# A change to a kernel

A Trainium2 kernel in raw Bass. Each change is traced through the code before it is run; then its result is given, and at the end why.

## The inputs

From the reference program:

~~~python
kernel_name = 'mk_vit_tower_d1_tok_img1024_r4_d382f7'
~~~

The reference program's inputs, by name, type and shape:

~~~text
x: float32 [16, 3, 96, 96]
L0_tok_W: float32 [256, 768]
L0_tok_b: float32 [256]
L0_attn_ln1_w: float32 [256]
L0_attn_ln1_b: float32 [256]
L0_attn_ln2_w: float32 [256]
L0_attn_ln2_b: float32 [256]
L0_attn_att_tmk: float32 [1, 1, 256]
L0_attn_att_tmv: float32 [1, 1, 256]
L0_attn_att_tmr: float32 [1, 1, 256]
L0_attn_time_decay: float32 [256]
L0_attn_time_first: float32 [256]
L0_attn_Wk: float32 [256, 256]
L0_attn_Wv: float32 [256, 256]
L0_attn_Wr: float32 [256, 256]
L0_attn_Wo: float32 [256, 256]
L0_attn_ffn_tmk: float32 [1, 1, 256]
L0_attn_ffn_tmr: float32 [1, 1, 256]
L0_attn_Wkey: float32 [1024, 256]
L0_attn_Wrec: float32 [256, 256]
L0_attn_Wval: float32 [256, 1024]
L0_ffn_w_gate: float32 [768, 256]
L0_ffn_w_up: float32 [768, 256]
L0_ffn_w_down: float32 [256, 768]
~~~

## The kernel

This version passes the check below. Parts that the changes do not touch are left out, as marked.

~~~python
import concourse.bass as bass
from concourse import mybir
from contextlib import ExitStack
P = 128
D = 256
FB = D // P
IMGS, TOK = 16, 36
NT = IMGS * TOK
PATCH = 3 * 16 * 16
PK = PATCH // P
WARM = 5
WARM2 = 10
WARM4, WARM5 = 8, 14
PIECES = 3
CH = 2
CI = IMGS // CH
CT = NT // CH
TP = TOK + 1
PW = CI * TP
HK = 1024 // P
FF = 768
FK = FF // P
QB = 32
NQB = FF * D // P // QB
LN_EPS = 1e-5
NEG = -1e38
RND = 1.5 * 2.0 ** 23
WTOP = 1024.0
QMAX = 32767.0
TINY = 1e-12
VECS = ["L0_tok_b", "L0_attn_ln1_w", "L0_attn_ln1_b", "L0_attn_ln2_w", "L0_attn_ln2_b", "L0_attn_att_tmk",
        "L0_attn_att_tmv", "L0_attn_att_tmr", "L0_attn_time_decay", "L0_attn_time_first", "L0_attn_ffn_tmk",
        "L0_attn_ffn_tmr"]
def build(nc, patches_d, vecs_d, wtok_d, wk_d, wv_d, wr_d, wo_d, wrec_d, wkey_d, wval_d, wgate_d, wup_d,
# ... lines 35 to 37 left out
    ALU = mybir.AluOpType
    ACT = mybir.ActivationFunctionType
    AX = mybir.AxisListType
    ctx = ExitStack()
    with ctx:
        def sb(name, *shape, dtype=fp32):
            return ctx.enter_context(nc.sbuf_tensor(name, list(shape), dtype))
        def sem(name):
            return ctx.enter_context(nc.semaphore(name))
# ... lines 47 to 73 left out
        dev = sb("dev", P, FB, NT)
        sq = sb("sq", P, FB, NT)
        lnr = sb("lnr", P, CH, 2, CT)
# ... lines 77 to 80 left out
        PT = FB * IMGS * TP
        arena = sb("arena", P, 12 * PT)
        def padded(i, n=1):
            return arena[:, i * PT:(i + n) * PT].rearrange("p (b i t) -> p b i t", i=IMGS, t=TP)
# ... lines 85 to 90 left out
        def plain(i):
            return arena[:, i * PT:i * PT + FB * NT].rearrange("p (b t) -> p b t", t=NT)
# ... lines 93 to 96 left out
        tmp = sb("tmp", P, FB, NT)
        def big(i):
            return arena[:, i * FK * NT:(i + 1) * FK * NT].rearrange("p (k t) -> p k t", t=NT)
        gate, up, sig = big(0), big(1), big(2)
        def half(t, n, dtype):
            w = FK * NT // 2
            return t[:, n * w:(n + 1) * w].bitcast(dtype).rearrange("p (k t) -> p k t", t=NT)
        gate_q, sig_q = half(arena, 6, int16), half(arena, 7, uint16)
        up_q, silu_q = half(front, 0, int16), half(front, 1, int16)
        prod_q, prod_hi, prod_lo = half(arena, 6, int16), half(arena, 7, fp16), half(arena, 0, fp16)
# ... lines 107 to 109 left out
        mx = sb("mx", P, 5, FK)
# ... lines 111 to 114 left out
        fac = sb("fac", P, 5)
# ... lines 116 to 118 left out
        ps = ctx.enter_context(nc.psum_tensor("ps", [P, 8, 512], fp32))
# ... lines 120 to 128 left out
        wt_done, wt_hi_ready, wt_lo_ready = sem("wt_done"), sem("wt_hi_ready"), sem("wt_lo_ready")
        (tok_done, mean_done, var_done, k_done, v_done, r_done, o_done, rec_done, key_done, val_done) = (
            sem(n) for n in ("tok_done", "mean_done", "var_done", "k_done", "v_done", "r_done", "o_done",
                             "rec_done", "key_done", "val_done"))
        gate_done, up_done, down_done = sem("gate_done"), sem("up_done"), sem("down_done")
        h_ready, dev_ready, sq_ready, ln_ready, rstd_ready = (
            sem(n) for n in ("h_ready", "dev_ready", "sq_ready", "ln_ready", "rstd_ready"))
        norm_ready, x0_ready, hn_ready, dm_ready, mix_ready = (
            sem(n) for n in ("norm_ready", "x0_ready", "hn_ready", "dm_ready", "mix_ready"))
# ... lines 138 to 146 left out
        x1_ready, hx_ready, relu_ready, hid_ready = (
            sem(n) for n in ("x1_ready", "hx_ready", "relu_ready", "hid_ready"))
        soft_ready, logsig_ready, recsig_ready, gated_ready, h2_ready = (
            sem(n) for n in ("soft_ready", "logsig_ready", "recsig_ready", "gated_ready", "h2_ready"))
        mx_ready, mx1_ready, mxt_done, top_ready, topb_done, scale_step, scale_ready = (
            sem(n) for n in ("mx_ready", "mx1_ready", "mxt_done", "top_ready", "topb_done", "scale_step",
                             "scale_ready"))
        mxsilu_ready = sem("mxsilu_ready")
        xq_ready, xhi_ready, xlo_ready = sem("xq_ready"), sem("xhi_ready"), sem("xlo_ready")
        gate_ready, up_ready = sem("gate_ready"), sem("up_ready")
        gq_ready, sig_ready, sigq_ready, silu_ready = (
            sem(n) for n in ("gq_ready", "sig_ready", "sigq_ready", "silu_ready"))
        tq_ready, uq_ready, prod_ready, oq_ready, ohi_ready, olo_ready, out_sc_ready, out_ready = (
            sem(n) for n in ("tq_ready", "uq_ready", "prod_ready", "oq_ready", "ohi_ready", "olo_ready",
                             "out_sc_ready", "out_ready"))
        def cols(t, c):
            return t[:, :, c * CT:(c + 1) * CT]
        def imgs(t, c, b=None):
            t = cols(t, c) if b is None else t[:, b, c * CT:(c + 1) * CT]
            return t.rearrange("p b (i t) -> p b i t" if b is None else "p (i t) -> p i t", t=TOK)
        def now(t, c, b=None):
            s = slice(c * CI, (c + 1) * CI)
            return t[:, :, s, 1:TP] if b is None else t[:, b, s, 1:TP]
        def before(t, c, b=None):
            s = slice(c * CI, (c + 1) * CI)
            return t[:, :, s, 0:TOK] if b is None else t[:, b, s, 0:TOK]
        def run(t, c, b):
            return t[:, b, c * CI:(c + 1) * CI, :].rearrange("p i t -> p (i t)")
        def bank(n, count=1):
            return ps[:, n, 0:CT] if count == 1 else ps[:, n:n + count, 0:CT]
        def bank_imgs(n):
            return ps[:, n:n + 2, 0:CT].rearrange("p b (i t) -> p b i t", t=TOK)
        def twice(ap):
            return ap.unsqueeze(1).to_broadcast([P, FB, CT])
        TOKB, MEAN1, VAR1 = (0, 2), (4, 5), (6, 7)
        KB, VB, RB = (0, 6), (2, 0), (4, 2)
        WTB = (0, 1, 0, 1, 0, 1, 0, 1, 2)
        OB, MEAN2, VAR2, RECB, KEYB, VALB = (4, 0), (6, 0), (7, 1), (4, 0), (2, 3), (6, 4)
        MEAN3, VAR3 = (6, 2), (7, 3)
        MEAN, VAR = (MEAN1, MEAN2, MEAN3), (VAR1, VAR2, VAR3)
        MXT, TOPB = 6, 7
        block = ctx.enter_context(nc.Block())
        @block.sync
        def _(sp):
            for j in range(PIECES):
                s = slice(j * PK // PIECES, (j + 1) * PK // PIECES)
                sp.dma_start(wtok[:, s, :], wtok_d[:, s, :]).then_inc(dma["in_wtok%d" % j], 16)
                sp.dma_start(patches[:, 0, s, :], patches_d[:, 0, s, :]).then_inc(dma["in_patch0_%d" % j], 16)
            sp.dma_start(patches[:, 1, :, :], patches_d[:, 1, :, :]).then_inc(dma["in_patch1"], 16)
            sp.dma_start(wk[:, :, :], wk_d).then_inc(dma["in_wk"], 16)
            sp.dma_start(wv[:, :, :], wv_d).then_inc(dma["in_wv"], 16)
            sp.dma_start(wr[:, :, :], wr_d).then_inc(dma["in_wr"], 16)
            sp.dma_start(wo[:, :, :], wo_d).then_inc(dma["in_wo"], 16)
            sp.dma_start(wrec[:, :, :], wrec_d).then_inc(dma["in_wrec"], 16)
            sp.dma_start(wkey[:, :, :], wkey_d).then_inc(dma["in_wkey"], 16)
            sp.dma_start(wval[:, :, :], wval_d).then_inc(dma["in_wval"], 16)
            for i, w in enumerate((wgate_d, wup_d, wdown_d)):
                sp.dma_start(ffn_raw[:, i, :], w).then_inc(dma["in_ffn%d" % i], 16)
            for c in range(CH):
                for m in range(FB):
                    sp.wait_ge(out_ready, FB * c + m + 1)
                    sp.dma_start(out_d[:, m, c * CT:(c + 1) * CT], x0[:, m, c * CT:(c + 1) * CT])\
                        .then_inc(dma["stored"], 16)
            sp.wait_ge(dma["stored"], 16 * CH * FB)
        @block.gpsimd
        def _(pool):
# ... lines 213 to 226 left out
            def divide(i):
                w3 = ffn_raw[:, i, :].rearrange("p (n q) -> p n q", q=QB)
                pool.wait_ge(binv_ready, i + 1)
                pool.tensor_tensor(w3, w3, binv[:, i, :].unsqueeze(2).to_broadcast([P, NQB, QB]),
                                   ALU.mult).then_inc(wdiv_ready, 1)
            def rescale(i):
                w3 = ffn_raw[:, i, :].rearrange("p (n q) -> p n q", q=QB)
                pool.wait_ge(wround_ready, i + 1)
                pool.wait_ge(brel_ready, i + 1)
                pool.tensor_tensor(w3, w3, bmax[:, i, :].unsqueeze(2).to_broadcast([P, NQB, QB]),
                                   ALU.mult).then_inc(wq_ready, 1)
            def bonus(c):
                pool.wait_ge(exp23_ready, c + 1)
                pool.wait_ge(v_ready, c + 1)
                pool.tensor_tensor(imgs(tmp, c), now(ex[3], c), imgs(v, c), ALU.mult).then_inc(n2_ready, 1)
            def outer_norm(c):
                pool.wait_ge(rstd_ready, c + 1)
                pool.tensor_tensor(cols(x0, c), cols(dev, c), twice(lnr[:, c, 0, :]), ALU.mult)\
                    .then_inc(x0_ready, 1)
            def bring(c):
                pool.wait_ge(exp01_ready, c + 1)
                pool.wait_ge(v_ready, c + 1)
                pool.tensor_tensor(now(ev, c), now(ex[1], c), imgs(v, c), ALU.mult).then_inc(ev_ready, 1)
            def numerator(c):
                pool.wait_ge(n2_ready, c + 1)
                pool.wait_ge(part_ready, 2 * c + 2)
                pool.tensor_tensor(cols(num, c), cols(num, c), cols(tmp, c), ALU.add).then_inc(num_ready, 1)
            outer_norm(0)
            outer_norm(1)
            bring(0)
            bonus(0)
            numerator(0)
            bring(1)
            bonus(1)
            numerator(1)
            def hx(c):
                pool.wait_ge(x1_ready, c + 1)
                pool.tensor_tensor(cols(h, c), cols(h, c), cols(x0, c), ALU.add).then_inc(hx_ready, 1)
            def squares(c):
                for m in range(HK):
                    pool.wait_ge(relu_ready, HK * c + m + 1)
                    t = hidden[:, m, c * CT:(c + 1) * CT]
                    pool.tensor_tensor(t, t, t, ALU.mult).then_inc(hid_ready, 1)
            hx(0)
            divide(0)
            divide(1)
            rescale(0)
            squares(0)
            rescale(1)
            hx(1)
            divide(2)
            rescale(2)
            squares(1)
            for m in range(FK):
                pool.wait_ge(sig_ready, m + 1)
                pool.tensor_scalar(sig_q[:, m, :], sig[:, m, :], 65536.0, 0.0, ALU.mult, ALU.add)\
                    .then_inc(sigq_ready, 1)
        @block.scalar
        def _(act):
            act.dma_start(vecs[:, :, :], vecs_d).then_inc(dma["in_vecs"], 16)
            act.preload_act_table_set("natural_log_exp_and_others")
            act.wait_ge(dma["in_vecs"], 16)
            act.activation(wneg[:, :], decay, ACT.Exp).then_inc(wneg_ready, 1)
            act.wait_ge(const_ready, 4)
            def embed(c, b):
                act.wait_ge(tok_done, FB * c + b + 1)
                act.activation(h[:, b, c * CT:(c + 1) * CT], bank(TOKB[c] + b), ACT.Identity,
                               bias=tok_b[:, b:b + 1]).then_inc(h_ready, 1)
            def square(n, c):
                act.wait_ge(dev_ready, CH * n + c + 1)
                act.activation(cols(sq, c), cols(dev, c), ACT.Square).then_inc(sq_ready, 1)
            def rstd(n, c):
                act.wait_ge(var_done, CH * n + c + 1)
                t = lnr[:, c, 0, :]
                act.activation(t, bank(VAR[n][c]), ACT.Ln, bias=eps1[:, :]).then_inc(ln_ready, 1)
                if n == 0:
                    act.activation(lnr[:, c, 1, :], bank(VAR[n][c]), ACT.Ln, bias=eps2[:, :],
                                   scale=1.0 + LN_EPS).then_inc(ln_ready, 1)
                    t = lnr[:, c, :, :]
                    act.wait_ge(ln_ready, 2 * (c + 1))
                else:
                    act.wait_ge(ln_ready, 2 * CH + CH * (n - 1) + c + 1)
                act.activation(t, t, ACT.Exp, scale=-0.5).then_inc(rstd_ready, 1)
            def key_out(c):
                act.wait_ge(k_done, c + 1)
                act.activation(now(kp, c), bank_imgs(KB[c]), ACT.Copy).then_inc(kp_ready, 1)
            def value_out(c):
                act.wait_ge(v_done, c + 1)
                act.activation(cols(v, c), bank(VB[c], 2), ACT.Copy).then_inc(v_ready, 1)
            def receptance_out(c):
                act.wait_ge(r_done, c + 1)
                act.activation(cols(ea, c), bank(RB[c], 2), ACT.Abs).then_inc(abs_ready, 1)
                act.wait_ge(abs_ready, c + 1)
                act.activation(cols(ea, c), cols(ea, c), ACT.Exp, scale=-1.0).then_inc(ea_ready, 1)
                act.activation(cols(z, c), bank(RB[c], 2), ACT.Copy).then_inc(z_ready, 1)
            def exps01(c):
                act.wait_ge(arg01_ready, c + 1)
                act.activation(now(ex01, c), now(ex01, c), ACT.Exp).then_inc(exp01_ready, 1)
            def exps23(c):
                act.wait_ge(diff_ready, FB * (c + 1))
                act.activation(now(ex[2], c), now(ex[3], c), ACT.Relu).then_inc(arg2_ready, 1)
                act.wait_ge(arg2_ready, c + 1)
                act.activation(now(ex[3], c), now(ex[3], c), ACT.Relu, scale=-1.0).then_inc(arg3_ready, 1)
                act.wait_ge(arg3_ready, c + 1)
                act.activation(now(ex23, c), now(ex23, c), ACT.Exp, scale=-1.0).then_inc(exp23_ready, 1)
            def lnden(c):
                act.wait_ge(scaled_ready, c + 1)
                act.activation(cols(den, c), cols(den, c), ACT.Ln).then_inc(lnden_ready, 1)
            def quot(c):
                act.wait_ge(logq_ready, c + 1)
                act.activation(cols(den, c), cols(den, c), ACT.Exp).then_inc(quot_ready, 1)
            def weights_out(g0, g1):
                flat = ffn_hi[:, :, :].rearrange("p a b -> p (a b)")
                for g in range(g0, g1):
                    act.wait_ge(wt_done, g + 1)
                    act.activation(flat[:, g * 512:(g + 1) * 512], ps[:, WTB[g], :], ACT.Copy)\
                        .then_inc(wt_hi_ready, 1)
            def soft(c):
                act.wait_ge(rec_done, c + 1)
                act.wait_ge(logq_ready, c + 1)
                act.wait_ge(scaled_ready, c + 1)
                act.activation(cols(z, c), bank(RECB[c], 2), ACT.Copy).then_inc(z_ready, 1)
                act.activation(cols(ea, c), bank(RECB[c], 2), ACT.Abs).then_inc(abs_ready, 1)
                act.wait_ge(abs_ready, CH + c + 1)
                act.activation(cols(ea, c), cols(ea, c), ACT.Exp, scale=-1.0).then_inc(ea_ready, 1)
                act.wait_ge(ea_ready, CH + c + 1)
                act.activation(cols(ea, c), cols(ea, c), ACT.Ln, bias=1.0).then_inc(soft_ready, 1)
            def recsig(c):
                act.wait_ge(logsig_ready, c + 1)
                act.activation(cols(ea, c), cols(ea, c), ACT.Exp).then_inc(recsig_ready, 1)
            def relu(c, m):
                act.wait_ge(key_done, HK * c + m + 1)
                if c == 0 and m == 0:
                    act.wait_ge(tok_done, FB * CH)
                act.activation(hidden[:, m, c * CT:(c + 1) * CT], bank(KEYB[m % 2]), ACT.Relu)\
                    .then_inc(relu_ready, 1)
            embed(0, 0)
            embed(0, 1)
            square(0, 0)
            embed(1, 0)
            rstd(0, 0)
            embed(1, 1)
            square(0, 1)
            key_out(0)
            rstd(0, 1)
            value_out(0)
            exps01(0)
            exps23(0)
            receptance_out(0)
            lnden(0)
            quot(0)
            key_out(1)
            value_out(1)
            exps01(1)
            receptance_out(1)
            exps23(1)
            square(1, 0)
            rstd(1, 0)
            lnden(1)
            quot(1)
            soft(0)
            for m in range(4):
                relu(0, m)
            square(1, 1)
            recsig(0)
            relu(0, 4)
            relu(0, 5)
            rstd(1, 1)
            relu(0, 6)
            relu(0, 7)
            soft(1)
# ... lines 398 to 412 left out
            act.preload_act_table_set("sigmoid_and_others")
            def evacuate(dst, i, done, ready, m):
                for c in range(CH):
                    act.wait_ge(done, CH * m + c + 1)
                    act.activation(dst[:, m, c * CT:(c + 1) * CT], bank((CH * m + c) % 6), ACT.Copy,
                                   scale=wrow[:, i, m:m + 1]).then_inc(ready, 1)
            def to_int(dst, src, i, m, ready):
                act.activation(dst[:, m, :], src[:, m, :], ACT.Copy, scale=fac[:, i:i + 1]).then_inc(ready, 1)
            act.wait_ge(wrow_ready, 3 * 2)
            for m in range(FK):
                evacuate(gate, 0, gate_done, gate_ready, m)
            act.wait_ge(scale_ready, 2)
            for m in range(FK):
                to_int(gate_q, gate, 1, m, gq_ready)
                evacuate(up, 1, up_done, up_ready, m)
                act.wait_ge(gq_ready, m + 1)
                act.activation(sig[:, m, :], gate_q[:, m, :], ACT.Sigmoid, scale=sc[:, 1:2])\
                    .then_inc(sig_ready, 1)
            act.wait_ge(scale_ready, 3)
            for m in range(FK):
                to_int(up_q, up, 2, m, uq_ready)
            act.wait_ge(scale_ready, 4)
            for m in range(FK):
                to_int(silu_q, sig, 3, m, tq_ready)
            weights_out(6, 9)
            act.wait_ge(scale_ready, 5)
            for m in range(FK):
                to_int(prod_q, up, 4, m, oq_ready)
        @block.vector
        def _(dve):
            def round_weights(i):
                dve.wait_ge(dma["in_ffn%d" % i], 16)
                w3 = ffn_raw[:, i, :].rearrange("p (n q) -> p n q", q=QB)
                dve.tensor_reduce(bmax[:, i, :], w3, AX.X, ALU.max, apply_absolute_value=True)\
                    .then_inc(bmax_ready, 1)
                dve.wait_ge(bmax_ready, i + 1)
                dve.tensor_scalar(bmax[:, i, :], bmax[:, i, :], 1.0 / 7.0, TINY, ALU.mult, ALU.max)\
                    .then_inc(bscale_ready, 1)
                dve.wait_ge(bscale_ready, i + 1)
                dve.reciprocal(binv[:, i, :], bmax[:, i, :]).then_inc(binv_ready, 1)
            def row_scales(i):
                blocks = FK if i < 2 else FB
                s3 = bmax[:, i, :].rearrange("p (m n) -> p m n", m=blocks)
                dve.tensor_reduce(wrow[:, i, 0:blocks], s3, AX.X, ALU.max).then_inc(wrow_ready, 1)
                dve.wait_ge(wrow_ready, 2 * i + 1)
                dve.reciprocal(wrinv[:, i, 0:blocks], wrow[:, i, 0:blocks]).then_inc(wrinv_ready, 1)
# ... lines 459 to 462 left out
                dve.tensor_scalar(wrow[:, i, 0:blocks], wrow[:, i, 0:blocks], 1.0 / WTOP, None, ALU.mult)\
                    .then_inc(wrow_ready, 1)
            def weights_low(g0, g1):
                flat, low = (t[:, :, :].rearrange("p a b -> p (a b)") for t in (ffn_hi, ffn_lo))
                for g in range(g0, g1):
                    s = slice(g * 512, (g + 1) * 512)
                    dve.wait_ge(wt_hi_ready, g + 1)
                    dve.tensor_tensor(low[:, s], ps[:, WTB[g], :], flat[:, s], ALU.subtract)\
                        .then_inc(wt_lo_ready, 1)
            def round_weights2(i):
                dve.wait_ge(wdiv_ready, i + 1)
                dve.tensor_scalar(ffn_raw[:, i, :], ffn_raw[:, i, :], RND, RND, ALU.add, ALU.subtract)\
                    .then_inc(wround_ready, 1)
            def deviation(n, c):
                src = x0 if n == 1 else h
                dve.wait_ge(mean_done, CH * n + c + 1)
                dve.tensor_tensor(cols(dev, c), cols(src, c), twice(bank(MEAN[n][c])), ALU.subtract)\
                    .then_inc(dev_ready, 1)
            def normalise(n, c):
                dve.wait_ge(rstd_ready, CH * n + c + 1)
                dst = tmp if n == 0 else dev
                dve.tensor_tensor(cols(dst, c), cols(dev, c), twice(lnr[:, c, 1 if n == 0 else 0, :]), ALU.mult)\
                    .then_inc(norm_ready, 1)
            def affine(n, c):
                dve.wait_ge(norm_ready, CH * n + c + 1)
                for b in range(FB):
                    w, o = ((ln1_w, ln1_b), (ln2_w, ln2_b))[n]
                    dve.tensor_scalar(now(hn, c, b), imgs(tmp if n == 0 else dev, c, b), w[:, b:b + 1], o[:, b:b + 1],
                                      ALU.mult, ALU.add).then_inc(hn_ready, 1)
            def shift(n, c):
                dve.wait_ge(hn_ready, FB * (CH * n + c + 1))
                if n == 1:
                    dve.wait_ge(rw_ready, c + 1)
                dve.tensor_tensor(imgs(dm, c), now(hn, c), before(hn, c), ALU.subtract).then_inc(dm_ready, 1)
            def mix(n, c, j):
                dve.wait_ge(dm_ready, CH * n + c + 1)
                dst, m = (((xk, tmk), (xv, tmv), (xr, tmr)) if n == 0 else ((xr, ftmr), (xk, ftmk)))[j]
                for b in range(FB):
                    dve.scalar_tensor_tensor(imgs(dst, c, b), imgs(dm, c, b), m[:, b:b + 1],
                                             before(hn, c, b), ALU.mult, ALU.add).then_inc(mix_ready, 1)
            def maxima(c):
                dve.wait_ge(kp_ready, c + 1)
                for b in range(FB):
                    dve.tensor_tensor_scan(run(pp, c, b), wseg[:, b, :, :].rearrange("p i t -> p (i t)"),
                                           run(kp, c, b), NEG, ALU.add, ALU.max).then_inc(pp_ready, 1)
            def exponents(c):
                dve.wait_ge(pp_ready, FB * (c + 1))
                for b in range(FB):
                    dve.scalar_tensor_tensor(now(ex[0], c, b), before(pp, c, b), wneg[:, b:b + 1],
                                             now(pp, c, b), ALU.add, ALU.subtract)
                dve.tensor_tensor(now(ex[1], c), now(kp, c), now(pp, c), ALU.subtract).then_inc(arg01_ready, 1)
            def bonus_exponents(c):
                for b in range(FB):
                    dve.scalar_tensor_tensor(now(ex[3], c, b), now(kp, c, b), first[:, b:b + 1],
                                             before(pp, c, b), ALU.add, ALU.subtract).then_inc(diff_ready, 1)
            def weight_state(c):
                dve.wait_ge(exp01_ready, c + 1)
                for b in range(FB):
                    dve.tensor_tensor_scan(run(bb, c, b), run(ex[0], c, b), run(ex[1], c, b), 0.0,
                                           ALU.mult, ALU.add).then_inc(state_ready, 1)
            def value_state(c):
                dve.wait_ge(ev_ready, c + 1)
                for b in range(FB):
                    dve.tensor_tensor_scan(run(aa, c, b), run(ex[0], c, b), run(ev, c, b), 0.0,
                                           ALU.mult, ALU.add).then_inc(state_ready, 1)
            def fraction(c):
                dve.wait_ge(exp23_ready, c + 1)
                dve.wait_ge(state_ready, 2 * FB * (c + 1))
                dve.tensor_tensor(imgs(den, c), now(ex[2], c), before(bb, c), ALU.mult).then_inc(part_ready, 1)
                dve.tensor_tensor(imgs(num, c), now(ex[2], c), before(aa, c), ALU.mult).then_inc(part_ready, 1)
                dve.wait_ge(part_ready, 2 * c + 1)
                dve.tensor_tensor(imgs(den, c), imgs(den, c), now(ex[3], c), ALU.add).then_inc(frac_ready, 1)
                dve.wait_ge(frac_ready, c + 1)
                dve.wait_ge(ea_ready, c + 1)
                dve.scalar_tensor_tensor(cols(den, c), cols(ea, c), 1.0, cols(den, c), ALU.add, ALU.mult)\
                    .then_inc(scaled_ready, 1)
            def logq(c):
                dve.wait_ge(lnden_ready, c + 1)
                dve.wait_ge(z_ready, c + 1)
                dve.scalar_tensor_tensor(cols(den, c), cols(z, c), 0.0, cols(den, c), ALU.min, ALU.subtract)\
                    .then_inc(logq_ready, 1)
            def rwkv(c):
                dve.wait_ge(quot_ready, c + 1)
                dve.wait_ge(num_ready, c + 1)
                dve.tensor_tensor(cols(xk, c), cols(num, c), cols(den, c), ALU.mult).then_inc(rw_ready, 1)
            def residual(c):
                dve.wait_ge(o_done, c + 1)
                dve.tensor_tensor(cols(x0, c), cols(x0, c), bank(OB[c], 2), ALU.add).then_inc(x1_ready, 1)
            def logsig(c):
                dve.wait_ge(soft_ready, c + 1)
                dve.scalar_tensor_tensor(cols(ea, c), cols(z, c), 0.0, cols(ea, c), ALU.min, ALU.subtract)\
                    .then_inc(logsig_ready, 1)
            def channel_out(c):
                dve.wait_ge(recsig_ready, c + 1)
                dve.wait_ge(hx_ready, c + 1)
                s = slice(c * CT, (c + 1) * CT)
                for b in range(FB):
                    dve.wait_ge(val_done, FB * c + b + 1)
                    dve.tensor_tensor(xv[:, b, s], ea[:, b, s], bank(VALB[c] + b), ALU.mult)\
                        .then_inc(gated_ready, 1)
                    dve.wait_ge(gated_ready, FB * c + b + 1)
                    dve.tensor_tensor(h[:, b, s], h[:, b, s], xv[:, b, s], ALU.add).then_inc(h2_ready, 1)
            dve.wait_ge(wneg_ready, 1)
            dve.tensor_scalar(wneg[:, :], wneg[:, :], -1.0, None, ALU.mult).then_inc(wneg_ready, 1)
            dve.wait_ge(wneg_ready, 2)
            dve.memset(wseg[:, :, :, 1:TP], 0.0).then_inc(wseg_ready, 1)
# ... lines 569 to 573 left out
            deviation(0, 0)
            normalise(0, 0)
            dve.wait_ge(const_ready, 10)
            affine(0, 0)
            shift(0, 0)
            mix(0, 0, 0)
            deviation(0, 1)
            mix(0, 0, 1)
            mix(0, 0, 2)
            maxima(0)
            exponents(0)
            bonus_exponents(0)
            normalise(0, 1)
            weight_state(0)
            affine(0, 1)
            value_state(0)
            fraction(0)
            shift(0, 1)
            logq(0)
            mix(0, 1, 0)
            rwkv(0)
            mix(0, 1, 1)
            mix(0, 1, 2)
            maxima(1)
            exponents(1)
            residual(0)
            bonus_exponents(1)
            deviation(1, 0)
            weight_state(1)
            value_state(1)
            fraction(1)
            normalise(1, 0)
            affine(1, 0)
            shift(1, 0)
            mix(1, 0, 0)
            mix(1, 0, 1)
            logq(1)
            rwkv(1)
            round_weights(0)
            logsig(0)
            round_weights(1)
            row_scales(0)
            residual(1)
            round_weights2(0)
            deviation(1, 1)
            row_scales(1)
            round_weights2(1)
            normalise(1, 1)
            affine(1, 1)
# ... lines 623 to 631 left out
            normalise(2, 0)
            dve.wait_ge(norm_ready, 2 * CH + 1)
            dve.tensor_reduce(mx[:, 0, 0:1], cols(dev, 0), AX.XY, ALU.max, apply_absolute_value=True)\
                .then_inc(mx_ready, 1)
# ... lines 636 to 639 left out
            normalise(2, 1)
            dve.wait_ge(norm_ready, 2 * CH + 2)
            dve.tensor_reduce(mx[:, 0, 1:2], cols(dev, 1), AX.XY, ALU.max, apply_absolute_value=True)\
                .then_inc(mx_ready, 1)
            def reduce_max(i, count, ready, seen):
                dve.wait_ge(ready, seen)
                dve.tensor_reduce(mx1[:, i:i + 1], mx[:, i, 0:count], AX.X, ALU.max).then_inc(mx1_ready, 1)
            def core_max(i):
                dve.wait_ge(mxt_done, i + 1)
                dve.tensor_reduce(top[0:1, i:i + 1], ps[0:1, MXT, 0:P], AX.X, ALU.max).then_inc(top_ready, 1)
            steps = [0]
            def small(ins):
                steps[0] += 1
                ins.then_inc(scale_step, 1)
                dve.wait_ge(scale_step, steps[0])
            def scale(i, one):
                dve.wait_ge(topb_done, i + 1)
                if one is None:
                    small(dve.tensor_scalar(sc[:, i:i + 1], ps[:, TOPB, 0:1], 1.0 / QMAX, TINY, ALU.mult, ALU.max))
                    dve.reciprocal(fac[:, i:i + 1], sc[:, i:i + 1]).then_inc(scale_ready, 1)
                    return
                small(dve.tensor_scalar(sc[:, i:i + 1], ps[:, TOPB, 0:1], one[1], TINY, ALU.mult, ALU.max))
                small(dve.reciprocal(isc[:, i:i + 1], sc[:, i:i + 1]))
                dve.tensor_scalar(fac[:, i:i + 1], isc[:, i:i + 1], one[0], None, ALU.mult).then_inc(scale_ready, 1)
            def worth(i, a, b):
                small(dve.tensor_scalar(raw[:, i:i + 1], a, b, None, ALU.mult))
                small(dve.tensor_scalar(unit[:, i:i + 1], raw[:, i:i + 1], 1.0 / QMAX, None, ALU.mult))
                return raw[:, i:i + 1], unit[:, i:i + 1]
            reduce_max(0, CH, mx_ready, CH)
            weights_low(4, 6)
            core_max(0)
            scale(0, None)
            dve.wait_ge(scale_ready, 1)
            for c in range(CH):
                dve.tensor_scalar(cols(x_q, c), cols(dev, c), fac[:, 0:1], None, ALU.mult).then_inc(xq_ready, 1)
                dve.wait_ge(xq_ready, c + 1)
                dve.tensor_copy(cols(x_hi, c), cols(x_q, c)).then_inc(xhi_ready, 1)
                dve.wait_ge(xhi_ready, c + 1)
                dve.tensor_tensor(cols(x_lo, c), cols(x_q, c), cols(x_hi, c), ALU.subtract).then_inc(xlo_ready, 1)
            for m in range(FK):
                dve.wait_ge(gate_ready, CH * (m + 1))
                dve.tensor_reduce(mx[:, 1, m:m + 1], gate[:, m, :], AX.X, ALU.max, apply_absolute_value=True)\
                    .then_inc(mx_ready, 1)
            by_x = worth(1, sc[:, 0:1], 1.0)
            reduce_max(1, FK, mx_ready, CH + FK)
            core_max(1)
            scale(1, by_x)
            by_silu = worth(3, sc[:, 1:2], 1.0 / 65536.0)
            for m in range(FK + 3):
                if m < FK:
                    dve.wait_ge(up_ready, CH * (m + 1))
                    dve.tensor_reduce(mx[:, 2, m:m + 1], up[:, m, :], AX.X, ALU.max, apply_absolute_value=True)\
                        .then_inc(mx_ready, 1)
                if m == FK - 1:
                    reduce_max(2, FK, mx_ready, CH + 2 * FK)
                j = m - 1
                if 0 <= j < FK:
                    dve.wait_ge(sigq_ready, j + 1)
                    dve.tensor_tensor(sig[:, j, :], sig_q[:, j, :], gate_q[:, j, :], ALU.mult)\
                        .then_inc(silu_ready, 1)
                if m == FK - 1:
                    core_max(2)
                j = m - 2
                if 0 <= j < FK:
                    dve.wait_ge(silu_ready, j + 1)
                    dve.tensor_reduce(mx[:, 3, j:j + 1], sig[:, j, :], AX.X, ALU.max, apply_absolute_value=True)\
                        .then_inc(mxsilu_ready, 1)
                if m == FK - 1:
                    scale(2, by_x)
            reduce_max(3, FK, mxsilu_ready, FK)
            core_max(3)
            scale(3, by_silu)
            for m in range(FK + 1):
                if m < FK:
                    dve.wait_ge(uq_ready, m + 1)
                    dve.wait_ge(tq_ready, m + 1)
                    dve.tensor_tensor(up[:, m, :], silu_q[:, m, :], up_q[:, m, :], ALU.mult).then_inc(prod_ready, 1)
                if m == 0:
                    by_prod = worth(4, sc[:, 2:3], sc[:, 3:4])
                else:
                    dve.wait_ge(prod_ready, m)
                    dve.tensor_reduce(mx[:, 4, m - 1:m], up[:, m - 1, :], AX.X, ALU.max,
                                      apply_absolute_value=True).then_inc(mx_ready, 1)
            reduce_max(4, FK, mx_ready, CH + 3 * FK)
            weights_low(6, 7)
            core_max(4)
            weights_low(7, 8)
            scale(4, by_prod)
            dve.tensor_scalar(out_sc[:, :], wrow[:, 2, 0:FB], sc[:, 4:5], None, ALU.mult).then_inc(out_sc_ready, 1)
            weights_low(8, 9)
            for m in range(FK):
                dve.wait_ge(oq_ready, m + 1)
                dve.tensor_copy(prod_hi[:, m, :], prod_q[:, m, :]).then_inc(ohi_ready, 1)
                dve.wait_ge(ohi_ready, m + 1)
                dve.tensor_tensor(prod_lo[:, m, :], prod_q[:, m, :], prod_hi[:, m, :], ALU.subtract)\
                    .then_inc(olo_ready, 1)
            dve.wait_ge(out_sc_ready, 1)
            for c in range(CH):
                for m in range(FB):
                    dve.wait_ge(down_done, FB * c + m + 1)
                    s = slice(c * CT, (c + 1) * CT)
                    dve.scalar_tensor_tensor(x0[:, m, s], bank(FB * c + m), out_sc[:, m:m + 1], h[:, m, s],
                                             ALU.mult, ALU.add).then_inc(out_ready, 1)
        @block.tensor
        def _(pe):
            def product(dst, w, src, m, c, blocks, rhs=None):
                for k in range(blocks):
                    r = src[:, k, c * CT:(c + 1) * CT] if rhs is None else rhs(k)
                    last = pe.matmul(dst, w[:, k, m * P:(m + 1) * P], r, start=(k == 0), stop=(k == blocks - 1))
                return last
# ... lines 750 to 759 left out
            def embed(c, m, k0, k1):
# ... lines 761 to 765 left out
                if k1 == PK:
                    last.then_inc(tok_done, 1)
            def spread(dst, src, c):
                for k in range(FB):
                    last = pe.matmul(dst, mean_w[:, :], src[:, k, c * CT:(c + 1) * CT], start=(k == 0),
                                     stop=(k == FB - 1))
                return last
            def project(w, src, banks, done, c):
                for m in range(FB):
                    last = product(bank(banks[c] + m), w, src, m, c, FB)
                last.then_inc(done, 1)
            def key_head(c):
                if c == 0:
                    pe.wait_ge(dma["in_wk"], 16)
                    pe.wait_ge(h_ready, FB * CH)
                else:
                    pe.wait_ge(ln_ready, 2 * CH)
                pe.wait_ge(mix_ready, 3 * FB * c + FB)
                project(wk, xk, KB, k_done, c)
            def value_head(c):
                if c == 0:
                    pe.wait_ge(dma["in_wv"], 16)
                else:
                    pe.wait_ge(kp_ready, 1)
                pe.wait_ge(mix_ready, 3 * FB * c + 2 * FB)
                project(wv, xv, VB, v_done, c)
            def receptance_head(c):
                if c == 0:
                    pe.wait_ge(dma["in_wr"], 16)
                    pe.wait_ge(dev_ready, CH)
                else:
                    pe.wait_ge(v_ready, 1)
                pe.wait_ge(mix_ready, 3 * FB * (c + 1))
                project(wr, xr, RB, r_done, c)
            def weights(g0, g1):
                for g in range(g0, g1):
                    i = g // 3
                    pe.wait_ge(wq_ready, i + 1)
                    if g == 0:
                        pe.wait_ge(ident_ready, 1)
                        pe.wait_ge(z_ready, 2 * CH)
                        pe.wait_ge(abs_ready, 2 * CH)
                    if 2 <= g < 8:
                        pe.wait_ge(wt_lo_ready, g - 1)
                    kb, mb = (FB, FK) if i < 2 else (FK, FB)
                    for j in range(4):
                        k, m = divmod(4 * (g % 3) + j, mb)
                        last = pe.transpose(ps[:, WTB[g], j * P:(j + 1) * P],
                                            ffn_raw[:, i, (m * kb + k) * P:(m * kb + k + 1) * P], ident[:, :])
                    last.then_inc(wt_done, 1)
            def wkv_out(c):
                if c == 0:
                    pe.wait_ge(dma["in_wo"], 16)
                    pe.wait_ge(z_ready, 1)
                    pe.wait_ge(abs_ready, 1)
                else:
                    pe.wait_ge(v_ready, CH)
                pe.wait_ge(rw_ready, c + 1)
                project(wo, xk, OB, o_done, c)
            def warm(count, b):
                for _ in range(count):
                    pe.matmul(ps[:, b, 0:P], mean_w[:, :], mean_w[:, :], start=True, stop=True)
            def mean1(c):
                pe.wait_ge(h_ready, FB * (c + 1))
                spread(bank(MEAN1[c]), h, c).then_inc(mean_done, 1)
            def var1(c):
                pe.wait_ge(sq_ready, c + 1)
                spread(bank(VAR1[c]), sq, c).then_inc(var_done, 1)
            pe.wait_ge(const_ready, 1)
            warm(WARM, 7)
            embed_first()
            mean1(0)
            embed(1, 0, 0, 4)
            var1(0)
            embed(1, 0, 4, PK)
            embed(1, 1, 0, PK)
            mean1(1)
            key_head(0)
            var1(1)
            value_head(0)
            receptance_head(0)
            key_head(1)
            wkv_out(0)
            value_head(1)
            def mean2(c):
                pe.wait_ge(x1_ready, c + 1)
                if c == 0:
                    pe.wait_ge(kp_ready, CH)
                spread(bank(MEAN2[c]), x0, c).then_inc(mean_done, 1)
            def var2(c):
                pe.wait_ge(sq_ready, CH + c + 1)
                spread(bank(VAR2[c]), sq, c).then_inc(var_done, 1)
            def receptance(c):
                if c == 0:
                    pe.wait_ge(dma["in_wrec"], 16)
                else:
                    pe.wait_ge(dev_ready, CH + 2)
                    pe.wait_ge(ln_ready, 3 * CH)
                pe.wait_ge(mix_ready, 3 * FB * CH + 2 * FB * c + FB)
                project(wrec, xr, RECB, rec_done, c)
# ... lines 866 to 876 left out
            def values(c):
                if c == 0:
                    pe.wait_ge(dma["in_wval"], 16)
                    pe.wait_ge(dev_ready, CH + 1)
                    pe.wait_ge(ln_ready, 2 * CH + 1)
                else:
                    pe.wait_ge(z_ready, CH + 1)
# ... lines 884 to 891 left out
            def mean3(c):
                pe.wait_ge(h2_ready, FB * (c + 1))
                if c == 1:
                    pe.wait_ge(relu_ready, HK * CH)
                spread(bank(MEAN3[c]), h, c).then_inc(mean_done, 1)
            def var3(c):
                pe.wait_ge(sq_ready, 2 * CH + c + 1)
                spread(bank(VAR3[c]), sq, c).then_inc(var_done, 1)
# ... lines 900 to 925 left out
            def spread_max(i):
                pe.wait_ge(mx1_ready, i + 1)
                if i == 0:
                    pe.wait_ge(dev_ready, 3 * CH)
                    pe.wait_ge(ln_ready, 4 * CH)
                    pe.wait_ge(const_ready, 2)
                else:
                    pe.wait_ge(scale_ready, i)
                pe.transpose(ps[0:1, MXT, 0:P], mx1[:, i:i + 1], ident[:, :]).then_inc(mxt_done, 1)
                pe.wait_ge(top_ready, i + 1)
                pe.matmul(ps[:, TOPB, 0:1], ones_row[0:1, :], top[0:1, i:i + 1], start=True, stop=True)\
                    .then_inc(topb_done, 1)
            def split_product(dst, w, hi, lo, k, m, c, start, stop):
                ws, cs = slice(m * P, (m + 1) * P), slice(c * CT, (c + 1) * CT)
                pe.matmul(dst, w[0][:, k, ws], hi[:, k, cs], start=start, stop=False)
                pe.matmul(dst, w[0][:, k, ws], lo[:, k, cs], start=False, stop=False)
                return pe.matmul(dst, w[1][:, k, ws], hi[:, k, cs], start=False, stop=stop)
            def expand(w, done, ready, before_ready):
                for m in range(FK):
                    for c in range(CH):
# ... lines 946 to 948 left out
                        if n >= 6:
                            pe.wait_ge(ready, n - 5)
                        if m == 0 and w is wgate:
                            pe.wait_ge(xlo_ready, c + 1)
                        for k in range(FB):
                            last = split_product(bank(n % 6), w, x_hi, x_lo, k, m, c, k == 0, k == FB - 1)
                        last.then_inc(done, 1)
            spread_max(0)
            warm(WARM4, 5)
            pe.wait_ge(wt_lo_ready, 6)
            expand(wgate, gate_done, gate_ready, None)
            spread_max(1)
            expand(wup, up_done, up_ready, gate_ready)
            spread_max(2)
            pe.wait_ge(up_ready, CH * FK)
            weights(6, 9)
            spread_max(3)
            pe.wait_ge(prod_ready, FK - 3)
            warm(WARM5, 5)
            spread_max(4)
            warm(WARM4, 5)
            pe.wait_ge(wt_lo_ready, 9)
            for c in range(CH):
                for k in range(FK):
                    pe.wait_ge(olo_ready, k + 1)
                    for m in range(FB):
                        last = split_product(bank(FB * c + m), wdown, prod_hi, prod_lo, k, m, c, k == 0, k == FK - 1)
                        if k == FK - 1:
                            last.then_inc(down_done, 1)
def kernel(**inputs):
    import numpy as np
    import concourse.bacc as bacc
    from concourse.bass_utils import run_bass_kernel_spmd
    def inner(w):
        return w.reshape(-1, P, w.shape[1]).transpose(1, 0, 2)
    def outer(w):
        return w.reshape(-1, P, w.shape[1]).transpose(1, 0, 2).reshape(P, -1)
    g = {n: np.asarray(a) for n, a in inputs.items()}
# ... lines 987 to 999 left out
    for name, a in arrays.items():
        feeds[name + "_dram"] = np.ascontiguousarray(a)
        args.append(nc.dram_tensor(name + "_dram", a.shape, mybir.dt.float32, kind="ExternalInput").ap())
    out = nc.dram_tensor("out_dram", (P, FB, NT), mybir.dt.float32, kind="ExternalOutput").ap()
# ... lines 1004 to 1008 left out
~~~

## The check

Each version is built for the chip and then run in the instruction-level simulator with its race detector on. The run must end, and the outputs must be finite and agree with the reference within bounds. A version can fail by a data race, a semaphore race, a deadlock, NaN or inf, wrong values, a read of memory that it has not written, or a refusal by the build. The simulator fills memory that was never written with NaN and refuses most reads of bytes that still belong to an earlier tile.

## Change 1, to the kernel above

~~~diff
--- before.py
+++ after.py
@@ -8,7 +8,8 @@
 NT = IMGS * TOK
 PATCH = 3 * 16 * 16
 PK = PATCH // P
-WARM = 5
+WARM = 9
+WARM1 = 8
 WARM2 = 10
 WARM4, WARM5 = 8, 14
 PIECES = 3
@@ -156,6 +157,7 @@
         gate_ready, up_ready = sem("gate_ready"), sem("up_ready")
         gq_ready, sig_ready, sigq_ready, silu_ready = (
             sem(n) for n in ("gq_ready", "sig_ready", "sigq_ready", "silu_ready"))
+        uq_odd_ready, tq_odd_ready, oq0_ready = sem("uq_odd_ready"), sem("tq_odd_ready"), sem("oq0_ready")
         tq_ready, uq_ready, prod_ready, oq_ready, ohi_ready, olo_ready, out_sc_ready, out_ready = (
             sem(n) for n in ("tq_ready", "uq_ready", "prod_ready", "oq_ready", "ohi_ready", "olo_ready",
                              "out_sc_ready", "out_ready"))
@@ -243,6 +245,11 @@
                 pool.wait_ge(rstd_ready, c + 1)
                 pool.tensor_tensor(cols(x0, c), cols(dev, c), twice(lnr[:, c, 0, :]), ALU.mult)\
                     .then_inc(x0_ready, 1)
+            def inner_norm(c):
+                pool.wait_ge(norm_ready, c)
+                pool.wait_ge(rstd_ready, c + 1)
+                pool.tensor_tensor(cols(tmp, c), cols(dev, c), twice(lnr[:, c, 1, :]), ALU.mult)\
+                    .then_inc(norm_ready, 1)
             def bring(c):
                 pool.wait_ge(exp01_ready, c + 1)
                 pool.wait_ge(v_ready, c + 1)
@@ -252,10 +259,11 @@
                 pool.wait_ge(part_ready, 2 * c + 2)
                 pool.tensor_tensor(cols(num, c), cols(num, c), cols(tmp, c), ALU.add).then_inc(num_ready, 1)
             outer_norm(0)
-            outer_norm(1)
+            inner_norm(1)
             bring(0)
             bonus(0)
             numerator(0)
+            outer_norm(1)
             bring(1)
             bonus(1)
             numerator(1)
@@ -277,10 +285,21 @@
             divide(2)
             rescale(2)
             squares(1)
-            for m in range(FK):
-                pool.wait_ge(sig_ready, m + 1)
-                pool.tensor_scalar(sig_q[:, m, :], sig[:, m, :], 65536.0, 0.0, ALU.mult, ALU.add)\
-                    .then_inc(sigq_ready, 1)
+            def to_int(dst, src, i, m, ready):
+                pool.wait_ge(scale_ready, i + 1)
+                pool.tensor_scalar(dst[:, m, :], src[:, m, :], fac[:, i:i + 1], 0.0, ALU.mult, ALU.add)\
+                    .then_inc(ready, 1)
+            for m in range(FK + 1):
+                if m < FK:
+                    to_int(gate_q, gate, 1, m, gq_ready)
+                if m:
+                    pool.wait_ge(sig_ready, m)
+                    pool.tensor_scalar(sig_q[:, m - 1, :], sig[:, m - 1, :], 65536.0, 0.0, ALU.mult, ALU.add)\
+                        .then_inc(sigq_ready, 1)
+            for m in range(1, FK, 2):
+                to_int(up_q, up, 2, m, uq_odd_ready)
+            for m in range(1, FK, 2):
+                to_int(silu_q, sig, 3, m, tq_odd_ready)
         @block.scalar
         def _(act):
             act.dma_start(vecs[:, :, :], vecs_d).then_inc(dma["in_vecs"], 16)
@@ -373,15 +392,15 @@
             exps01(0)
             exps23(0)
             receptance_out(0)
+            key_out(1)
             lnden(0)
             quot(0)
-            key_out(1)
             value_out(1)
             exps01(1)
-            receptance_out(1)
-            exps23(1)
             square(1, 0)
             rstd(1, 0)
+            exps23(1)
+            receptance_out(1)
             lnden(1)
             quot(1)
             soft(0)
@@ -423,20 +442,19 @@
                 evacuate(gate, 0, gate_done, gate_ready, m)
             act.wait_ge(scale_ready, 2)
             for m in range(FK):
-                to_int(gate_q, gate, 1, m, gq_ready)
                 evacuate(up, 1, up_done, up_ready, m)
                 act.wait_ge(gq_ready, m + 1)
                 act.activation(sig[:, m, :], gate_q[:, m, :], ACT.Sigmoid, scale=sc[:, 1:2])\
                     .then_inc(sig_ready, 1)
             act.wait_ge(scale_ready, 3)
-            for m in range(FK):
+            for m in range(0, FK, 2):
                 to_int(up_q, up, 2, m, uq_ready)
             act.wait_ge(scale_ready, 4)
-            for m in range(FK):
+            for m in range(0, FK, 2):
                 to_int(silu_q, sig, 3, m, tq_ready)
             weights_out(6, 9)
             act.wait_ge(scale_ready, 5)
-            for m in range(FK):
+            for m in range(1, FK):
                 to_int(prod_q, up, 4, m, oq_ready)
         @block.vector
         def _(dve):
@@ -547,6 +565,7 @@
                 dve.tensor_tensor(cols(xk, c), cols(num, c), cols(den, c), ALU.mult).then_inc(rw_ready, 1)
             def residual(c):
                 dve.wait_ge(o_done, c + 1)
+                dve.wait_ge(x0_ready, c + 1)
                 dve.tensor_tensor(cols(x0, c), cols(x0, c), bank(OB[c], 2), ALU.add).then_inc(x1_ready, 1)
             def logsig(c):
                 dve.wait_ge(soft_ready, c + 1)
@@ -583,17 +602,16 @@
             maxima(0)
             exponents(0)
             bonus_exponents(0)
-            normalise(0, 1)
+            affine(0, 1)
             weight_state(0)
-            affine(0, 1)
+            shift(0, 1)
             value_state(0)
+            mix(0, 1, 0)
             fraction(0)
-            shift(0, 1)
+            mix(0, 1, 1)
             logq(0)
-            mix(0, 1, 0)
+            mix(0, 1, 2)
             rwkv(0)
-            mix(0, 1, 1)
-            mix(0, 1, 2)
             maxima(1)
             exponents(1)
             residual(0)
@@ -601,12 +619,12 @@
             deviation(1, 0)
             weight_state(1)
             value_state(1)
-            fraction(1)
             normalise(1, 0)
             affine(1, 0)
             shift(1, 0)
             mix(1, 0, 0)
             mix(1, 0, 1)
+            fraction(1)
             logq(1)
             rwkv(1)
             round_weights(0)
@@ -666,8 +684,9 @@
                 small(dve.tensor_scalar(unit[:, i:i + 1], raw[:, i:i + 1], 1.0 / QMAX, None, ALU.mult))
                 return raw[:, i:i + 1], unit[:, i:i + 1]
             reduce_max(0, CH, mx_ready, CH)
-            weights_low(4, 6)
+            weights_low(4, 5)
             core_max(0)
+            weights_low(5, 6)
             scale(0, None)
             dve.wait_ge(scale_ready, 1)
             for c in range(CH):
@@ -685,25 +704,24 @@
             core_max(1)
             scale(1, by_x)
             by_silu = worth(3, sc[:, 1:2], 1.0 / 65536.0)
-            for m in range(FK + 3):
+            for m in range(FK + 1):
                 if m < FK:
                     dve.wait_ge(up_ready, CH * (m + 1))
                     dve.tensor_reduce(mx[:, 2, m:m + 1], up[:, m, :], AX.X, ALU.max, apply_absolute_value=True)\
                         .then_inc(mx_ready, 1)
                 if m == FK - 1:
                     reduce_max(2, FK, mx_ready, CH + 2 * FK)
-                j = m - 1
-                if 0 <= j < FK:
-                    dve.wait_ge(sigq_ready, j + 1)
-                    dve.tensor_tensor(sig[:, j, :], sig_q[:, j, :], gate_q[:, j, :], ALU.mult)\
-                        .then_inc(silu_ready, 1)
+                if m:
+                    dve.wait_ge(silu_ready, m)
+                    dve.tensor_reduce(mx[:, 3, m - 1:m], sig[:, m - 1, :], AX.X, ALU.max,
+                                      apply_absolute_value=True).then_inc(mxsilu_ready, 1)
                 if m == FK - 1:
                     core_max(2)
-                j = m - 2
-                if 0 <= j < FK:
-                    dve.wait_ge(silu_ready, j + 1)
-                    dve.tensor_reduce(mx[:, 3, j:j + 1], sig[:, j, :], AX.X, ALU.max, apply_absolute_value=True)\
-                        .then_inc(mxsilu_ready, 1)
+                if m < FK:
+                    dve.wait_ge(sigq_ready, m + 1)
+                    dve.wait_ge(gq_ready, m + 1)
+                    dve.tensor_tensor(sig[:, m, :], sig_q[:, m, :], gate_q[:, m, :], ALU.mult)\
+                        .then_inc(silu_ready, 1)
                 if m == FK - 1:
                     scale(2, by_x)
             reduce_max(3, FK, mxsilu_ready, FK)
@@ -711,8 +729,8 @@
             scale(3, by_silu)
             for m in range(FK + 1):
                 if m < FK:
-                    dve.wait_ge(uq_ready, m + 1)
-                    dve.wait_ge(tq_ready, m + 1)
+                    dve.wait_ge(uq_odd_ready if m % 2 else uq_ready, m // 2 + 1)
+                    dve.wait_ge(tq_odd_ready if m % 2 else tq_ready, m // 2 + 1)
                     dve.tensor_tensor(up[:, m, :], silu_q[:, m, :], up_q[:, m, :], ALU.mult).then_inc(prod_ready, 1)
                 if m == 0:
                     by_prod = worth(4, sc[:, 2:3], sc[:, 3:4])
@@ -726,13 +744,19 @@
             weights_low(7, 8)
             scale(4, by_prod)
             dve.tensor_scalar(out_sc[:, :], wrow[:, 2, 0:FB], sc[:, 4:5], None, ALU.mult).then_inc(out_sc_ready, 1)
-            weights_low(8, 9)
+            dve.wait_ge(scale_ready, 5)
+            dve.tensor_scalar(prod_q[:, 0, :], up[:, 0, :], fac[:, 4:5], None, ALU.mult).then_inc(oq0_ready, 1)
             for m in range(FK):
-                dve.wait_ge(oq_ready, m + 1)
+                if m == 0:
+                    dve.wait_ge(oq0_ready, 1)
+                else:
+                    dve.wait_ge(oq_ready, m)
                 dve.tensor_copy(prod_hi[:, m, :], prod_q[:, m, :]).then_inc(ohi_ready, 1)
                 dve.wait_ge(ohi_ready, m + 1)
                 dve.tensor_tensor(prod_lo[:, m, :], prod_q[:, m, :], prod_hi[:, m, :], ALU.subtract)\
                     .then_inc(olo_ready, 1)
+                if m == 0:
+                    weights_low(8, 9)
             dve.wait_ge(out_sc_ready, 1)
             for c in range(CH):
                 for m in range(FB):
@@ -844,9 +868,10 @@
             var1(1)
             value_head(0)
             receptance_head(0)
+            warm(WARM1, 7)
             key_head(1)
+            value_head(1)
             wkv_out(0)
-            value_head(1)
             def mean2(c):
                 pe.wait_ge(x1_ready, c + 1)
                 if c == 0:
@@ -963,14 +988,14 @@
             pe.wait_ge(up_ready, CH * FK)
             weights(6, 9)
             spread_max(3)
-            pe.wait_ge(prod_ready, FK - 3)
+            pe.wait_ge(prod_ready, FK - 2)
             warm(WARM5, 5)
             spread_max(4)
             warm(WARM4, 5)
-            pe.wait_ge(wt_lo_ready, 9)
             for c in range(CH):
                 for k in range(FK):
                     pe.wait_ge(olo_ready, k + 1)
+                    pe.wait_ge(wt_lo_ready, 7 + 3 * k // FK)
                     for m in range(FB):
                         last = split_product(bank(FB * c + m), wdown, prod_hi, prod_lo, k, m, c, k == 0, k == FK - 1)
                         if k == FK - 1:
~~~

### Trace

1. The diff in order.
- Constants: `WARM` goes from 5 to 9, and `WARM1 = 8` is new.
- New semaphores `uq_odd_ready`, `tq_odd_ready`, `oq0_ready`.
- Pool: `inner_norm(1)` is new (tmp, dev, lnr, `norm_ready`). `outer_norm(1)` moves behind `numerator(0)`.
- Pool: `to_int` for gate_q, and for the odd m of up_q and silu_q.
- ACT: `key_out(1)` is earlier; `square(1, 0)`, `rstd(1, 0)`, `exps23(1)`, `receptance_out(1)` are reordered. The integer loops shrink.
- DVE: `residual` waits on `x0_ready`. `normalise(0, 1)` is gone, mixes are interleaved, `fraction(1)` is later, `weights_low` is split, the silu loop is shifted, and `prod_q` block 0 is made here.
- PE: `warm(WARM1, 7)` before `key_head(1)`, `value_head(1)` before `wkv_out(0)`, `prod_ready` threshold FK-2, and per-k `wt_lo_ready` waits.

2. `norm_ready` now has two incrementing engines. Can a wait be met by different increments? DVE `normalise(0, 0)` makes 1. Pool runs `pool.wait_ge(norm_ready, c)` with c=1, so its increment makes 2. DVE `affine(0, 1)` waits for `CH * 0 + 1 + 1` = 2 before `normalise(1, 0)` makes 3. Each value has one origin, so there is no semaphore race.

3. Data of `inner_norm(1)`: it reads dev columns 288:576 and lnr[1,1] after `rstd_ready` 2, which follows `dev_ready` 2 through square, var1 and rstd. It writes tmp columns of c=1. `bonus(1)` rewrites them only after `exp23_ready` 2, which lies behind `affine(0, 1)` on DVE. That closes.

4. `outer_norm(1)` runs later and reads dev c=1 and lnr[1,0]. Could `deviation(1, 1)` overwrite dev first? It stands after `residual(1)`, which now has `dve.wait_ge(x0_ready, c + 1)` = 2. `rstd(1, 1)` needs `var_done`, which needs that new dev. The same line covers x0 itself.

5. Does the reorder deadlock? `key_out(1)` needs `k_done` 2, so `key_head(1)` needs `mix_ready` 3*2*1+2 = 8, from `mix(0, 1, 0)`. On DVE that stands before `fraction(0)` and needs `norm_ready` 2 from Pool, itself needing `rstd_ready` 2, which ACT issues before `value_out(0)`. `value_state(0)` before it needs `ev_ready` 1, from ACT steps ahead of `key_out(1)`. `fraction(0)` needs `ea_ready` 1 from `receptance_out(0)`, also ahead. `value_head(1)` needs `mix_ready` 10, from `mix(0, 1, 1)`, before `logq(0)`. No cycle shows. The call site of `receptance_head(1)` is not printed, so `receptance_out(1)` cannot be followed fully.

6. The added `warm(WARM1, 7)`. The body is `pe.matmul(ps[:, b, 0:P], mean_w[:, :], mean_w[:, :], start=True, stop=True)`, eight writes to bank 7, columns 0:128, with no wait in it. Who else uses bank 7 then? `TOKB, MEAN1, VAR1 = (0, 2), (4, 5), (6, 7)`, so `bank(VAR1[1])` is bank 7, columns 0:288. The PE order is `key_head(0)`, `var1(1)`, `value_head(0)`, `receptance_head(0)`, `warm(WARM1, 7)`, `key_head(1)`.
`var1(1)` writes the variance and increments `var_done` to 2. ACT `rstd(0, 1)` then reads it twice: `act.activation(t, bank(VAR[n][c]), ACT.Ln, bias=eps1[:, :])` and the same bank with `eps2`. Those reads take `ln_ready` to 4.

7. Does some PE wait between `var1(1)` and the warm imply `ln_ready` 4?
- `value_head(0)`: `in_wv`, and `mix_ready` 3*2*0+4 = 4.
- `receptance_head(0)`: `in_wr`, `dev_ready` 2, `mix_ready` 6.
- The wait that guards bank 7, `pe.wait_ge(ln_ready, 2 * CH)`, is inside `key_head(1)`, after the warm.

Could `mix_ready` 6 carry the order indirectly? The sixth increment is `mix(0, 0, 2)` on DVE. Ahead of it are `deviation(0, 0)`, `normalise(0, 0)` (`rstd_ready` 1), `affine(0, 0)`, `shift(0, 0)`, `mix(0, 0, 0)`, `deviation(0, 1)` (`mean_done` 2) and `mix(0, 0, 1)`. None waits on `rstd_ready` 2, `ln_ready` 4 or Pool's `norm_ready` 2. `dev_ready` 2 comes before the square that feeds `var1(1)`, so it says nothing of the readers. The DMA semaphores come from plain input loads. Nothing orders the ACT reads before the warm writes.

8. Could the overlap be harmless? The warm overwrites variance columns 0:128 on all 128 partitions with the product of `mean_w` with itself, and ACT sits behind `key_out(0)` before it reads. Even with lucky timing the accesses are unordered. The Trainium skill's page "PSUM — Partial Sum Buffer" says a TensorE write and a ScalarE read of one bank and quadrant must be semaphore-guarded, and that collisions are not arbitrated. The suspicion stands: a write against a read in bank 7, columns 0:128.

9. Remaining places: `value_head(1)` before `wkv_out(0)`. VB[1] is banks 0,1, last read by `key_out(0)`; `pe.wait_ge(kp_ready, 1)` covers that. OB[0] is banks 4,5, guarded by `z_ready` 1 and `abs_ready` 1.

10. Integer path. Pool `to_int(gate_q, ...)` waits `scale_ready` 2; ACT waits `gq_ready` m+1, and DVE waits both `sigq_ready` and `gq_ready` before overwriting sig. For odd m=1,3,5 the DVE thresholds m//2+1 are 1,2,3, matching three Pool increments; even m=0,2,4 match three ACT ones. `oq_ready` has five increments for m=1..5, with wait m. All operands are SBUF, and the pointer scalar is a [P,1] slice of `fac`, a legal form.

11. The down product. `7 + 3 * k // FK` is 7,7,8,8,9,9 for k=0..5. At c=0, k=0, m=1 it writes bank 1, read by `weights_low(7, 8)`, whose increment is 8, while the wait is only for 7. Is that open? `olo_ready` 1 is incremented by a DVE instruction issued after that read. The skill's PSUM page calls the VectorE queue strict FIFO, and `prod_lo` block 0 is made after waits on `scale_ready` 5, `oq0_ready` and `ohi_ready`, so it lies behind the read in the DVE stream. Bank 2 for c=1 follows the wait for 9 at c=0, k=4.

12. Weighing: the one clear fault is step 7, and it occurs early in the kernel, before any later path matters. It needs no particular schedule, because no semaphore chain links the `ln_ready` increments of c=1 to the warm. If the warm did land early, wrong variances would follow, but the race detector would be expected to report the unordered pair first. The forecast is a data race on PSUM bank 7 between the `warm(WARM1, 7)` matmuls and ACT's Ln reads in `rstd(0, 1)`.

Verdict before the run: it fails with a data race (chance of passing: 5 in 100).

### Result

The version failed with a data race.

~~~text
PsumBankConflict: PSUM bank conflict (core 0): Activation READ(ps) and the earlier PE WRITE(ps) both use PSUM bank 7, partitions 0-31, and nothing orders them: the earlier instruction is PE instruction #55 and engine Activation is only synchronized with PE instructions through #45.
Prior Instruction I-958 :  PE Matmult out=[dt.float32@ps_set+3584:[[4096, 128], [1, 128]]] in=[dt.float32@mean_w_set:[[128, 128], [1, 128]], dt.float32@mean_w_set:[[128, 128], [1, 128]]] start_tensor_calc=True stop_tensor_calc=True tile_size=(128, 128) tile_position=(0, 0) 
Current Instruction I-234 : ACT Activation wait:S[var_done]>=2 out=[dt.float32@lnr_set+576:[[1152, 128], [1, 288]]] in=[dt.float32@ps_set+3584:[[4096, 128], [1, 288]], dt.float32@eps1_set:[[1, 128], [1, 1]], 1, 0] func=ActivationFunctionType.Ln  update:S[ln_ready]++1
~~~

## Trying a fix

Steps 6 and 7 found it: PE #55 is a `warm(WARM1, 7)` matmul, I-234 the first Ln of `rstd(0, 1)`, and Activation knows PE only through #45. Bank 6 suits: `rstd(0, 0)` has left it before `mix_ready` 2, which `key_head(0)` awaits.

~~~diff
--- before.py
+++ after.py
@@ -869,5 +869,5 @@
             value_head(0)
             receptance_head(0)
-            warm(WARM1, 7)
+            warm(WARM1, 6)
             key_head(1)
             value_head(1)
~~~

Bank 6 last held `VAR1[0]`. Both Ln reads precede `rstd_ready` 1, which `normalise(0, 0)` awaits before `mix(0, 0, 0)`. `key_head(1)` then overwrites banks 6 and 7 in PE queue order, with `ln_ready` 4 still guarding bank 7. No count changes and no wait is added. The remaining risk is a second fault hidden by the first, perhaps in the reordered steps around the left-out call of `receptance_head(1)`. Chance of passing: 85 in 100.

The patched version passed the check.

The run confirms that bank 6 serves where bank 7 did not, and it shows no second fault; the patched version was not run on a chip. The patch cures the fault: the eight matmuls now write a bank whose readers were already ordered before them. Nothing of the change is given up but the bank number. Moving the `ln_ready` wait ahead of the warm would also do, holding it until the reads end.

## Why change 1 failed

The deciding rule is in the message and in the Trainium skill's PSUM page: guard the accesses of two engines by bank and quadrant. Before the change, the `ln_ready` wait in `key_head(1)` stood ahead of the next write to the bank. A chip is exposed too: an overlap raises `PSUM_COLLISION` and may return wrong reads, and an early warm replaces variances.

The trace in hindsight. Step 7 decided it: it listed the printed PE waits between `var1(1)` and the warm, followed `mix_ready` 6 back through DVE, and found none that implies `ln_ready` 4. It passed over DVE's `const_ready` 10 wait, whose increments are not printed; the message settles that no order came from there.

Step 5 is loose on `ev_ready` 1: Pool's `bring(0)` raises it, after ACT's `exps01(0)` and `value_out(0)`. The step left `receptance_out(1)` open, because the call of `receptance_head(1)` is not printed; the patched version shows no deadlock. Step 11's case, which the step closed through `olo_ready` 1 and the order of the DVE stream, stands unchanged in the patched version, and the check accepted it.

To carry over. When filler matmuls are added to a PE stream, check that a wait ahead of them, directly or through other engines, orders them after the last access of another engine to their PSUM bank; a wait inside the next real product comes too late.
